# A change to a kernel

A Trainium2 kernel in raw Bass. Each change is traced through the code before it is run; then its result is given, and at the end why.

## The inputs

The reference program's inputs, by name, type and shape:

~~~text
L0_attn_x: float32 [2, 1024, 128]
L0_attn_w_qkv: float32 [128, 3072]
L0_attn_w_out: float32 [1024, 128]
L0_attn_b_out: float32 [128]
L0_attn_logit_scale: float32 [16, 1, 1]
L0_ffn_Wr: float32 [128, 8]
L0_ffn_W1: float32 [8, 128, 512]
L0_ffn_b1: float32 [8, 512]
L0_ffn_W2: float32 [8, 512, 128]
L0_ffn_b2: float32 [8, 128]
L0_c: float32 [2, 128]
L0_wmod: float32 [128, 768]
L1_attn_w_qkv: float32 [128, 3072]
L1_attn_w_o: float32 [1024, 128]
L1_attn_log_p: float32 [16, 1, 1]
L1_attn_log_a: float32 [16, 1, 1]
L1_attn_w1: float32 [32, 32]
L1_attn_b1: float32 [32]
L1_attn_w2: float32 [32, 16]
L1_attn_b2: float32 [16]
L1_ffn_router_weight: float32 [32, 128]
L1_ffn_e_score_correction_bias: float32 [32]
L1_ffn_gate_up_proj: float32 [32, 128, 128]
L1_ffn_down_proj: float32 [32, 128, 64]
L1_ffn_shared_gate: float32 [256, 128]
L1_ffn_shared_up: float32 [256, 128]
L1_ffn_shared_down: float32 [128, 256]
L1_c: float32 [2, 128]
L1_wmod: float32 [128, 768]
~~~

## The kernel

This version passes the check below. Parts that the changes do not touch are left out, as marked.

~~~python
from contextlib import ExitStack
import concourse.bass as bass
import numpy as np
from concourse import mybir
F32 = mybir.dt.float32
F16 = mybir.dt.float16
U32 = mybir.dt.uint32
ALU = mybir.AluOpType
ACT = mybir.ActivationFunctionType
AX = mybir.AxisListType
P = 128
B = 2
N = 1024
D = 128
H = 16
DH = 64
NT = N // P
# ... lines 18 to 26 left out
class Core:
# ... lines 28 to 35 left out
    def signals(self, names):
        out = []
        for n in names.split():
            if n not in self.named:
                self.named[n] = self.ctx.enter_context(self.nc.semaphore(n))
            out.append(self.named[n])
        return out
# ... lines 43 to 50 left out
def modulation(core, X, ident, tri, ones, expo, mod, gate, rows):
    nc, ins = core.nc, core.ins
    cond_in, rest_in, ones_made, condT_ready, modulated, act_step, dve_step = core.signals(
# ... lines 54 to 135 left out
def layer_norm(core, X, xT, ident, expo, shift, scale, bias_row=None, loads=None):
    nc = core.nc
    summed, averaged, centered, squared, sq_summed, powered, normed, biased, xhatT, evac = core.signals(
# ... lines 139 to 199 left out
def project_qkv(core, layer, b, xT, w_qkv, qT, kT, V, ident, extra, q_dram=None,
                load=None, weights=None, q_stored=None, qs=None):
    nc = core.nc
    (x_copied, q_made, k_made, v_made, v_out, squared_q, squared_k, dve_step, inverted, rooted, product,
     q_ready, k_ready, qT_made, kT_made, qT_out, kT_out, q_copied) = core.signals(
        "x_copied q_made k_made v_made v_out squared_q squared_k dve_step inverted rooted product "
        "q_ready k_ready qT_made kT_made qT_out kT_out q_copied")
    core.clear_signals()
    with ExitStack() as c:
# ... lines 209 to 229 left out
        if layer == 1:
            @block.gpsimd
            def _(pool):
                pool.sem_inc(q_ready, 1)
                pool.sem_inc(k_ready, 1)
# ... lines 235 to 279 left out
        def _(act):
# ... lines 281 to 284 left out
            def root(t, j):
                act.wait_ge(inverted, 2 * t + j + 1)
# ... lines 287 to 318 left out
            act.sem_inc(v_out, 2)
            act.sem_inc(kT_out, 2)
# ... lines 321 to 326 left out
        def _(dve):
            def normalize(t, j, first):
# ... lines 329 to 334 left out
                if j == 0:
                    nc.vector.reciprocal(rn[j][:, :], rn[j][:, :]).then_inc(dve_step, 1)
                    dve.wait_ge(dve_step, 5 * t + 3)
                    nc.vector.tensor_tensor(rn[j][:, :], rn[j][:, :], extra[:, :], op=ALU.mult).then_inc(inverted, 1)
                else:
                    nc.vector.reciprocal(rn[j][:, :], rn[j][:, :]).then_inc(inverted, 1)
# ... lines 341 to 362 left out
            def tile(t, first, last):
                step = normalize if layer == 0 else rotate
                step(t, 0, first)
# ... lines 366 to 368 left out
                step(t, 1, first)
            copy_x(0)
            if layer == 0:
                dve.sem_inc(q_ready, 1)
                dve.sem_inc(k_ready, 1)
# ... lines 374 to 377 left out
            if layer == 1:
                i = TILES[0]
# ... lines 380 to 385 left out
def cosine_attention(core, b, X, qT, kT, V, w_out, ones, room, gate, loads=None):
    nc = core.nc
    (s_made, exp_made, acc_step, sum_made, inv_made, pv_made, oT_out, y_made, y_scaled, x_done) = core.signals(
        "s_made exp_made acc_step sum_made inv_made pv_made oT_out y_made y_scaled x_done")
    core.clear_signals()
    RING, KB = 5, N // P
    groups = [(half, a) for half in range(N // BANK) for a in range(NP)]
    steps = [(g, kb) for g in range(len(groups)) for kb in range(KB)]
    Y_AT = 14
    with ExitStack() as c:
# ... lines 396 to 400 left out
        S = [core.psum(c, "ca_s", 2 * BANK) for _ in range(2)]
# ... lines 402 to 405 left out
        def added(n):
            g, kb = steps[n]
# ... lines 408 to 413 left out
        def _(pe):
            def scores(n):
                g, kb = steps[n]
# ... lines 417 to 424 left out
            def values(n):
                g, kb = steps[n]
                half, a = groups[g]
                pe.wait_ge(exp_made, n + 1)
                if kb == 0 and g >= 2:
                    pe.wait_ge(oT_out, g - 1)
# ... lines 431 to 433 left out
                last.then_inc(pv_made, 1)
# ... lines 435 to 442 left out
            def project(half):
                pe.wait_ge(oT_out, NP * (half + 1))
# ... lines 445 to 451 left out
                last.then_inc(y_made, 1)
            for n in range(0, len(steps) + 2, 2):
                if n < len(steps):
# ... lines 455 to 461 left out
                if n == len(steps) // 2 + Y_AT:
# ... lines 463 to 466 left out
        def _(act):
            for n, (g, kb) in enumerate(steps):
                act.wait_ge(s_made, n + 1)
                if n >= RING:
                    act.wait_ge(pv_made, n - RING + 1)
# ... lines 472 to 475 left out
        def _(dve):
            def accumulate(n):
                g, kb = steps[n]
# ... lines 479 to 485 left out
            def invert(g, part):
                at = slice(part * BANK // 2, (part + 1) * BANK // 2)
                if part == 0:
                    dve.wait_ge(sum_made, g + 1)
                    if g:
                        dve.wait_ge(oT_out, g)
                nc.vector.reciprocal(inv[:, at], sums[:, at]).then_inc(inv_made, 1)
            def normalize(g):
                half, a = groups[g]
                dve.wait_ge(inv_made, 2 * g + 2)
                dve.wait_ge(pv_made, KB * g + KB)
                nc.vector.tensor_tensor(oT[:, a, half * BANK:(half + 1) * BANK], O[g % 2][:, :], inv[:, :], op=ALU.mult).then_inc(oT_out, 1)
            def residual(half):
                dve.wait_ge(y_made, half + 1)
                if half:
                    dve.wait_ge(x_done, half)
# ... lines 502 to 505 left out
                nc.vector.tensor_tensor(rows, rows, yg[:, :, :], op=ALU.add).then_inc(x_done, 1)
            for n, (g, kb) in enumerate(steps):
# ... lines 508 to 513 left out
                if n == len(steps) // 2 + Y_AT + 7:
# ... lines 515 to 526 left out
        at = 0
# ... lines 528 to 578 left out
def first_experts(core, X, xT, ident, tri, ones, gate_fm, m0, slot_x, slot_y, router_in, experts_in, slots_zeroed, kerple, raw, second, second_dram, raw_in, second_stored):
    nc, ins = core.nc, core.ins
    kerple_in, par, b1k, b2k, w1k, kron1, kron2, hid_tab, score_tab = kerple
    (banked, banked_out, kerple_act, kerple_dve, tab_made, multiplied, logits_made, act_step, dve_step, pick_made, counts_made, spread_made, back_made, rows_made, gate_rows_made, b1_in,
     index_made, scattered0, scattered1, xs_in0, xs_in1, xs_in2, xs_in3, turned, turned_out, h_made, g_made,
     y_made, y_copied, y_stored0, y_stored1, y0_in, y1_in0, y1_in1, y1_in2, y1_in3, mixed) = core.signals(
        "banked banked_out kerple_act kerple_dve tab_made multiplied logits_made act_step dve_step pick_made counts_made spread_made back_made rows_made gate_rows_made b1_in "
        "index_made scattered0 scattered1 xs_in0 xs_in1 xs_in2 xs_in3 turned turned_out h_made g_made "
        "y_made y_copied y_stored0 y_stored1 y0_in y1_in0 y1_in1 y1_in2 y1_in3 mixed")
# ... lines 588 to 593 left out
    with ExitStack() as c:
# ... lines 595 to 629 left out
        def _(sp):
# ... lines 631 to 633 left out
            for k in range(TOP0):
# ... lines 635 to 639 left out
                if k == 0:
                    sp.wait_ge(banked_out, sum(copies))
# ... lines 642 to 663 left out
        def _(pe):
# ... lines 665 to 690 left out
            for n, (src, _) in enumerate(batches):
                if n >= 2:
                    pe.wait_ge(banked_out, sum(copies[:n - 1]))
# ... lines 694 to 698 left out
            for to, lo, hi in table:
                last = nc.tensor.matmul(to[:, 0:hi - lo], w1k[0:64, :], hid_tab[0:64, lo:hi], start=True, stop=True)
            last.then_inc(multiplied, 1)
            def turn(i):
                k, j = divmod(i, NB)
                pe.wait_ge(xs_in[2 * k + (4 * j + 3) // (NC // 2)], 16)
                if i < 2:
                    pe.wait_ge(banked_out, sum(copies))
# ... lines 707 to 720 left out
            def down(n, part):
# ... lines 722 to 729 left out
                if part == 2:
                    last.then_inc(y_made, 1)
# ... lines 732 to 745 left out
        def _(act):
# ... lines 747 to 764 left out
            for u in range(NU * FC):
                n, f = divmod(u, FC)
                act.wait_ge(h_made, u + 1)
                if n >= 2:
                    act.wait_ge(y_made, n - 1)
                nc.scalar.activation(G[u % GRING][:, :], Hp[u % 2][:, 0:CAP0], ACT.Gelu, bias=m0.b1[:, n % E0, f:f + 1]).then_inc(g_made, 1)
        @block.vector
        def _(dve):
# ... lines 773 to 792 left out
            def choose(k):
# ... lines 794 to 798 left out
                nc.vector.sem_inc(pick_made, 1)
            def place_rows(k):
# ... lines 801 to 814 left out
                nc.vector.sem_inc(index_made, 1)
# ... lines 816 to 831 left out
            nc.vector.sem_inc(index_made, 1)
# ... lines 833 to 838 left out
            for of, lo, hi in table:
                nc.vector.tensor_scalar(hid_tab[:, lo:hi], of[:, 0:hi - lo], b1k[:, 0:1], None, op0=ALU.add).then_inc(kerple_dve, 1)
            dve.wait_ge(experts_in, 48)
            made = 0
            for n in range(NU + 1):
# ... lines 844 to 848 left out
                if n >= 1:
                    x = (n - 1) % E0
                    base = m0.b2[:, x * D:(x + 1) * D]
                    dve.wait_ge(y_made, n)
                    nc.vector.tensor_tensor(ys[n - 1][:, :, :], Yp[(n - 1) % 2][:, 0:3 * D].rearrange("p (c d) -> p c d", d=D),
                                            base.unsqueeze(1).to_broadcast([P, 3, D]), op=ALU.add).then_inc(y_copied, 1)
# ... lines 855 to 866 left out
def add_transposed(nc, dve, X, Y, yT, back, gate_fm, y_out, yT_made, x_done):
# ... lines 868 to 871 left out
    for j in range(T // BANK):
        dve.wait_ge(yT_made, j + 1)
        rows = X[:, 4 * j:4 * j + 4, :]
        nc.vector.tensor_tensor(rows, rows, back[j][:, :].rearrange("p (t d) -> p t d", d=D), op=ALU.add).then_inc(x_done, 1)
# ... lines 876 to 883 left out
def second_experts(core, X, xT, wts_dram, ident, tri, ones, gate_fm, router, loaded, second, second_in):
    nc = core.nc
    guT, dnT, rwT, sgT, suT, sdT = second.guT, second.dnT, second.rwT, second.sgT, second.suT, second.sdT
    (logits_made, act_step, dve_step, pick_made, counts_made, w_made, wT_made, wT_out, stored,
     sg_made, su_made, s_silu, s_copied, s_prod, s_down,
     wb_in0, wb_in1, g_made, u_made, g_cut, u_cut, u_scaled, silu_made, prod_made, down_made, y_out, yT_made, x_done) = core.signals(
        "logits_made act_step dve_step pick_made counts_made w_made wT_made wT_out stored "
        "sg_made su_made s_silu s_copied s_prod s_down "
        "wb_in0 wb_in1 g_made u_made g_cut u_cut u_scaled silu_made prod_made down_made y_out yT_made x_done")
# ... lines 893 to 897 left out
    with ExitStack() as c:
# ... lines 899 to 1030 left out
        def _(dve):
# ... lines 1032 to 1039 left out
            then(nc.vector.tensor_tensor(v[:, :, :], score[:, :, :], router.bias[:, :].unsqueeze(1).to_broadcast([P, TT, E1]), op=ALU.add))
            for t in range(TT):
                nc.vector.max(top[:, t, :], v[:, t, :]).then_inc(dve_step, 1)
            done += TT
            dve.wait_ge(dve_step, done)
            eighth = top[:, :, TOP1 - 1:TOP1].to_broadcast([P, TT, E1])
            then(nc.vector.tensor_tensor(gt[:, :, :], v[:, :, :], eighth, op=ALU.is_gt))
            then(nc.vector.tensor_tensor(eq[:, :, :], v[:, :, :], eighth, op=ALU.is_equal))
            then(nc.vector.tensor_reduce(room[:, :], gt[:, :, :], axis=AX.X, op=ALU.add))
            then(nc.vector.tensor_scalar(room[:, :], room[:, :], -1.0, float(TOP1), op0=ALU.mult, op1=ALU.add))
            then(nc.vector.tensor_tensor_scan(flat(rk), router.reset_e[:, :], flat(eq), 0.0, op0=ALU.mult, op1=ALU.add))
            then(nc.vector.tensor_tensor(rk[:, :, :], rk[:, :, :], wide(room), op=ALU.is_le))
            then(nc.vector.tensor_tensor(eq[:, :, :], eq[:, :, :], rk[:, :, :], op=ALU.mult))
            then(nc.vector.tensor_tensor(byt(OH), eq[:, :, :], gt[:, :, :], op=ALU.add))
            nc.vector.sem_inc(pick_made, 1)
            then(nc.vector.tensor_tensor(w[:, :, :], score[:, :, :], byt(OH), op=ALU.mult))
            then(nc.vector.tensor_reduce(s[:, :], w[:, :, :], axis=AX.X, op=ALU.add))
            then(nc.vector.tensor_scalar(s[:, :], s[:, :], 1e-20, None, op0=ALU.add))
            then(nc.vector.reciprocal(r[:, :], s[:, :]))
            then(nc.vector.tensor_tensor(w[:, :, :], w[:, :, :], wide(r), op=ALU.mult))
            dve.wait_ge(counts_made, 1)
            then(nc.vector.tensor_copy(flat(TO), pst[:, :]))
            then(nc.vector.tensor_tensor_scan(flat(RK), router.reset_t[:, :], flat(TO), 0.0, op0=ALU.mult, op1=ALU.add))
            then(nc.vector.tensor_tensor(flat(RK), flat(RK), flat(TO), op=ALU.subtract))
            then(nc.vector.tensor_tensor(flat(RK), flat(RK), psc[:, :], op=ALU.add))
            then(nc.vector.tensor_scalar(flat(RK), flat(RK), float(CAP1), 2.5, op0=ALU.is_le, op1=ALU.mult))
            then(nc.vector.tensor_tensor(w[:, :, :], w[:, :, :], byt(RK), op=ALU.mult))
            nc.vector.sem_inc(w_made, 1)
            dve.wait_ge(s_prod, SHARED)
            for n, (m, j) in enumerate(units):
                dve.wait_ge(g_made, n + 1)
                if n >= R:
                    dve.wait_ge(silu_made, n - R + 1)
                nc.vector.tensor_scalar(g[n % R][:, :], Gp[n % R][:, :], LIMIT, None, op0=ALU.min).then_inc(g_cut, 1)
                dve.wait_ge(u_made, n + 1)
                if n >= R:
                    dve.wait_ge(prod_made, n - R + 1)
                nc.vector.tensor_scalar(u[n % R][:, :], Up[n % R][:, :], LIMIT, -LIMIT, op0=ALU.min, op1=ALU.max).then_inc(u_cut, 1)
                dve.wait_ge(u_cut, n + 1)
                dve.wait_ge(wb_in[m % 2], 32 * (m // 2 + 1))
                nc.vector.tensor_tensor(u[n % R][:, :], u[n % R][:, :], WB[m % 2][:, j * BANK:(j + 1) * BANK],
                                        op=ALU.mult).then_inc(u_scaled, 1)
                dve.wait_ge(u_scaled, n + 1)
                dve.wait_ge(silu_made, n + 1)
                if n >= R:
                    dve.wait_ge(down_made, n - R + 1)
                else:
                    dve.wait_ge(s_down, SHARED)
                nc.vector.tensor_tensor(h[n % R][:, :], u[n % R][:, :], a[n % R][:, :], op=ALU.mult).then_inc(prod_made, 1)
            dve.wait_ge(down_made, len(units))
            add_transposed(nc, dve, X, Y, yT, Gp + Up, gate_fm, y_out, yT_made, x_done)
NG = 16
QA, QQ = 2, 4
ORIGIN = N
TABLE = ORIGIN + P
HID = 2 * H
QR = P // NG
TILES = [i for m in range(NT // 2) for i in (NT // 2 - 1 - m, NT // 2 + m)]
ROW = N + P
def load_kerple(core, sp, loaded, par, b1, b2, w1k, kron1, kron2, hid_tab, score_tab):
    nc, ins = core.nc, core.ins
    w1, w2 = ins["L1_attn_w1"], ins["L1_attn_w2"]
    with nc.allow_non_contiguous_dma(reason="a few small weights"):
        for q in range(QQ):
            cols = slice(HID * q, HID * (q + 1))
            for a in range(QA):
                lo = 64 * a + H * q
                sp.dma_start(kron1[lo:lo + H, cols], w1[0:H, :]).then_inc(loaded, 16)
            sp.dma_start(w1k[H * q:H * (q + 1), cols], w1[H:2 * H, :]).then_inc(loaded, 16)
            sp.dma_start(kron2[cols, H * q:H * (q + 1)], w2).then_inc(loaded, 16)
            sp.dma_start(b1[cols, :], ins["L1_attn_b1"].rearrange("(m a) -> m a", a=1)).then_inc(loaded, 16)
        for r in range(P // H):
            rows = slice(H * r, H * (r + 1))
            sp.dma_start(par[rows, 0:1], ins["L1_attn_log_p"].rearrange("h a c -> h (a c)")).then_inc(loaded, 16)
            sp.dma_start(par[rows, 1:2], ins["L1_attn_log_a"].rearrange("h a c -> h (a c)")).then_inc(loaded, 16)
            sp.dma_start(b2[rows, 0:1], ins["L1_attn_b2"].rearrange("(h a) -> h a", a=1)).then_inc(loaded, 16)
    sp.dma_start(hid_tab[:, :], ins["const_dist"]).then_inc(loaded, 16)
    sp.dma_start(score_tab[:, :], ins["const_mask"]).then_inc(loaded, 16)
def refined_attention(core, b, X, arena, kT, V, w_out, ident, gate, qs, q_stored, q_dram, kron1, kron2, hid_tab, score_tab, spare):
    nc = core.nc
# ... lines 1120 to 1128 stand in the diff
    HG = NG // 2
    chunks = [[(at, min(BANK, length[k] - at), min(4, BANK // min(BANK, length[k] - at))) for at in range(0, length[k], BANK)]
              for k in range(NT)]
    def width(k, g):
        m = chunks[k][-1][2]
        return TILES[k] * P + QR * (g // m * m + m)
    units = [(k, g, m, at, min(w, width(k, g) - at)) for k in range(NT) for g4 in range(0, NG, 4)
             for at, w, m in chunks[k] for g in range(g4, g4 + 4, m)]
    U = len(units)
    of_tile = [[n for n, u in enumerate(units) if u[0] == k] for k in range(NT)]
    entries = [(k, f, at, min(w, width(k, HG * f + HG - 1) - at), pair) for k in range(NT) for f in range(2)
               for at, w, m in chunks[k] for pair in ((0, 4), (1, 5), (2, 6), (3, 7))]
    J = len(entries)
    entry0 = [sum(x[0] < k for x in entries) for k in range(NT + 1)]
    needs = [max(j for j, x in enumerate(entries) if (x[0], x[1], x[2]) == (k, g // HG, at)) for k, g, m, at, w in units]
    sizes = [(4, 4, 5, 3) if length[k] > 6 * P else (4, 4, 4, 4) if length[k] > BANK else (7, 6, 3) if length[k] > 2 * P else (10, 6) if length[k] > P else (NG,)
             for k in range(NT)]
    behind = [LAG + (4 if length[k] > BANK else 5 if length[k] > P else 6) for k in range(NT)]
    steps, unit_step, ends, turns, value_blocks, o_at, y_at = [], [], {}, [], [], [], []
    entry = 0
    entry_step = []
    def add_entry():
        nonlocal entry
# ... lines 1152 to 1171 stand in the diff
        for size in sizes[k]:
            hi = lo + size
            last = unit_step[max(n for n in of_tile[k] if units[n][1] < hi)]
            ends[last] = (k, lo, hi)
            rate = 2 if hi == NG else 1
            begin = max(begin, last + behind[k] + 2)
            pieces = [(k, g, c) for g in range(lo, hi) for c in range(0, length[k] // P, 4)]
            turns += [(begin + i // rate, *x) for i, x in enumerate(pieces)]
            begin = turns[-1][0] + 1
            lo = hi
        blocks = [(begin + jb // 3, k, jb) for jb in range(length[k] // P)]
        value_blocks += blocks
        o_at.append(blocks[-1][0])
        y_at.append(o_at[-1] + 1)
    END = max(y_at) + 2
    turns_before = [sum(x[1] < k for x in turns) for k in range(NT + 1)]
    at_step = lambda m, kind: steps[m][1] if m < len(steps) and steps[m] and steps[m][0] == kind else None
    spread_at = {max(entry_step[entry0[k]] - 3, entry_step[entry0[k] - 1] + 1): k for k in range(1, NT)}
    zeroed = [(k, g) for k, g, m, at, w in units if at + w == width(k, g) for g in range(g, g + m) if width(k, g) < length[k]]
    refined_at = {m + LAG: n for n, m in enumerate(unit_step)}
    with ExitStack() as c:
        work = core.sbuf(c, "work", [P, SLOTS, N])
        own = core.sbuf(c, "stage", [P, 2 * BANK])
        stage = (own, spare)
        mx = core.sbuf(c, "mx", [P, 2, 2, NG])
        nmax = core.sbuf(c, "nmax", [P, 2, NG])
        esum = core.sbuf(c, "esum", [P, 2, NG])
        yg = core.sbuf(c, "yg", [P, D])
        PS = core.psum(c, "ps", 8 * BANK)
        bank = lambda n: PS[:, n * BANK:(n + 1) * BANK]
        block = c.enter_context(nc.Block())
        rows = arena[:, :].rearrange("p (g j) -> p g j", g=NG)
        def F(n):
            k, g, m, at, w = units[n]
            return rows[:, g:g + m, base[k] + at:base[k] + at + w]
        row = lambda k, g: rows[:, g, base[k]:base[k] + width(k, g)]
        hs = lambda n: work[:, n % SLOTS, :]
        oT = lambda k: rows[:, HG:HG + NP, base[k]:base[k] + P]
        front = [m for m in range(len(steps)) if steps[m]]
        place = {m: i for i, m in enumerate(front)}
        hp = lambda m, a: bank(2 * (place[m] % 2) + a)
        rp = bank(4)
        z = lambda t: bank(5 + t % 3)
        O = lambda half: bank(6 + half)
        y = bank(5)
        @block.sync
        def _(sp):
            sp.wait_ge(q_stored, 16 * NT * (b + 1))
            for j, (k, f, at, w, pair) in enumerate(entries):
                if j == entry0[k] and k:
# ... lines 1222 to 1229 stand in the diff
                for x, a in enumerate(pair):
                    sp.dma_start(rows[a:a + P - NP + 1:NP, HG * f:HG * f + HG, base[k] + at:base[k] + at + w],
                                 stage[j % 2][:, x * BANK:x * BANK + w]).then_inc(f_in[j % 2], 16)
        @block.tensor
        def _(pe):
            def scores(m, j):
                k, f, at, w, pair = entries[j]
                if place[m] >= 2:
                    pe.wait_ge(hp_read, 2 * (place[m] - 1))
                if j == entry0[k] and k:
                    pe.wait_ge(q_spread, 2 * k)
                for x, a in enumerate(pair):
                    last = nc.tensor.matmul(hp(m, x)[:, 0:w], qs[:, a, f, :], kT[:, a, at:at + w], start=True, stop=True)
                last.then_inc(s_made, 1)
            def hidden(m, n):
                k, g, groups, at, w = units[n]
                if place[m] >= 2:
                    pe.wait_ge(hp_read, 2 * (place[m] - 1))
                if n == 0 or needs[n] > max(needs[:n]):
                    for s in range(2):
                        landed = (needs[n] + 2 - s) // 2
                        if landed:
                            pe.wait_ge(f_in[s], 32 * landed)
                for a in range(QA):
                    half = slice(64 * a, 64 * a + 64)
                    last = nc.tensor.matmul(hp(m, a)[:, 0:groups * w].rearrange("p (g w) -> p g w", g=groups), kron1[half, :],
                                            F(n)[half, :, :], start=True, stop=True)
                last.then_inc(h_made, 1)
            def refine(n):
                w = units[n][2] * units[n][4]
                pe.wait_ge(gelu_made, n + 1)
                if n:
                    pe.wait_ge(f_made, n)
                for a in range(QA):
                    last = nc.tensor.matmul(rp[64 * a:64 * a + 64, 0:w], kron2[:, 0:64], hs(n)[:, a * BANK:a * BANK + w],
                                            start=True, stop=True)
                last.then_inc(r_made, 1)
            def transpose(t):
                _, k, g, c0 = turns[t]
                pe.wait_ge(p_normed, NG * k + g + 1)
                pe.wait_ge(padded, sum(x <= (k, g) for x in zeroed))
                if t >= 3:
                    pe.wait_ge(z_out, t - 2)
                if k and t < turns_before[k] + 3:
                    pe.wait_ge(oT_out, 2 * k)
                    pe.wait_ge(x_step, k)
                for c in range(c0, min(c0 + 4, length[k] // P)):
                    at = base[k] + c * P
                    last = nc.tensor.transpose(z(t)[:, (c - c0) * P:(c - c0 + 1) * P], rows[:, g, at:at + P], ident[:, :])
                last.then_inc(z_made, 1)
            def values(k, jb):
                if jb == 0:
                    pe.wait_ge(z_out, turns_before[k + 1])
                blocks = length[k] // P
                at = base[k] + jb * P
                for h in range(H):
                    j = h // 2
# ... lines 1287 to 1294 stand in the diff
                    last = nc.tensor.matmul(y[:, 0:D], oT(k)[:, j, :], w_out[:, j, :], start=(j == 0), stop=(j == NP - 1))
                last.then_inc(y_made, 1)
            for m in range(END):
                if at_step(m, "H") is not None:
                    hidden(m, at_step(m, "H"))
                if at_step(m, "S") is not None:
                    scores(m, at_step(m, "S"))
                if m in refined_at:
                    refine(refined_at[m])
                for step, k, jb in value_blocks:
                    if step == m:
                        values(k, jb)
                for t in range(len(turns)):
                    if turns[t][0] == m:
                        transpose(t)
                if m in y_at:
                    project(y_at.index(m))
        @block.scalar
        def _(act):
            def gelu(m, n):
                w = units[n][2] * units[n][4]
                act.wait_ge(hp_read, 2 * (place[m] + 1))
                h2 = hs(n).rearrange("p (a w) -> p a w", a=QA)[:, :, 0:w]
                nc.scalar.activation(h2, h2, ACT.Gelu).then_inc(gelu_made, 1)
            def exponential(k, g):
                act.wait_ge(max_made, NG * k + g + 1)
                nc.scalar.activation(row(k, g), row(k, g), ACT.Exp, bias=nmax[:, k % 2, g:g + 1],
                                     accum_out=esum[:, k % 2, g:g + 1]).then_inc(p_made, 1)
            def transposed_out(t):
                _, k, g, c0 = turns[t]
                blocks = min(4, length[k] // P - c0)
                act.wait_ge(z_made, t + 1)
                at = base[k] + c0 * P
                nc.scalar.activation(rows[:, g, at:at + blocks * P].rearrange("p (c h r) -> p c h r", h=H, r=QR),
                                     z(t)[:, 0:blocks * P].rearrange("p (c r h) -> p c h r", h=H, r=QR), ACT.Copy).then_inc(z_out, 1)
            def heads_out(k):
                act.wait_ge(pv_made, k + 1)
                if k:
                    act.wait_ge(y_made, k)
                nc.scalar.activation(oT(k)[:, 0:4, :], O(0).rearrange("p (j q) -> p j q", q=P), ACT.Copy).then_inc(oT_out, 1)
            for m in range(END):
                if at_step(m, "H") is not None:
                    gelu(m, at_step(m, "H"))
                for t in range(len(turns)):
                    if turns[t][0] == m:
                        transposed_out(t)
                if m - LAG - 1 in ends:
                    k, lo, hi = ends[m - LAG - 1]
                    for g in range(lo, hi):
                        exponential(k, g)
                if m in o_at:
                    heads_out(o_at.index(m))
        @block.gpsimd
        def _(pool):
            def add_kerple(n):
                k, g0, m, at, w = units[n]
                pool.wait_ge(h_made, n + 1)
                for g in range(g0, g0 + m):
                    end = base[k] + at + w
                    if (k, g) in zeroed and at + w == width(k, g):
                        nc.gpsimd.memset(rows[:, g, end:base[k] + length[k]], 0.0).then_inc(padded, 1)
                    start = ORIGIN - (TILES[k] * P + QR * g) + at
                    f = rows[:, g, base[k] + at:end]
                    last = nc.gpsimd.tensor_tensor(f, f, score_tab[:, start:start + w], op=ALU.add)
                last.then_inc(kerple_added, 1)
            for m in range(END):
                if at_step(m, "H") is not None:
                    add_kerple(at_step(m, "H"))
        @block.vector
        def _(dve):
            max_steps = 0
            def score_out(m, j):
                k, w = entries[j][0], entries[j][3]
                dve.wait_ge(s_made, j + 1)
                if k and j == entry0[k]:
                    dve.wait_ge(q_spread, 2 * k)
                if j >= 2:
                    dve.wait_ge(f_in[j % 2], 32 * (j // 2))
                pieces = lambda t: t.rearrange("p (x w) -> p x w", x=2)[:, :, 0:w]
                at = 2 * BANK * (place[m] % 2)
                nc.vector.tensor_scalar(pieces(stage[j % 2][:, :]), pieces(PS[:, at:at + 2 * BANK]), DH ** -0.5, None,
                                        op0=ALU.mult).then_inc(hp_read, 2)
            def spread(k):
                dve.wait_ge(q_in, 16 * k)
                dve.wait_ge(s_made, entry0[k])
                for e in range(2):
                    r = slice(DH * e, DH * e + DH)
                    nc.vector.tensor_copy(qs[r, :, :, :].rearrange("p a f (r s g) -> p (a f r) s g", s=2, g=HG)[:, :, e, :],
                                          stage[0][r, :].rearrange("p (x g) -> p x g", g=HG)).then_inc(q_spread, 1)
            def hidden(m, n):
                k, g, groups, at, w = units[n]
                dve.wait_ge(h_made, n + 1)
                if n >= SLOTS:
                    dve.wait_ge(r_made, n - SLOTS + 1)
                for a in range(QA):
                    for i in range(groups):
                        start = ORIGIN - (TILES[k] * P + QR * (g + i) + QR // QA * a) + at
                        last = nc.vector.tensor_tensor(hs(n)[:, a * BANK + i * w:a * BANK + i * w + w], hp(m, a)[:, i * w:i * w + w],
                                                       hid_tab[:, start:start + w], op=ALU.add)
                    last.then_inc(hp_read, 1)
            def refined(n):
                k, g, groups, at, w = units[n]
                dve.wait_ge(r_made, n + 1)
                dve.wait_ge(kerple_added, n + 1)
                for i in range(groups):
                    f = rows[:, g + i, base[k] + at:base[k] + at + w]
                    last = nc.vector.tensor_tensor_reduce(out=f, in0=rp[:, i * w:i * w + w], in1=f, scale=1.0, scalar=2 * NEG,
                                                          op0=ALU.add, op1=ALU.max,
                                                          accum_out=mx[:, k % 2, int(at > 0), g + i:g + i + 1])
                last.then_inc(f_made, 1)
            def maxima(m):
                nonlocal max_steps
                k, lo, hi = ends[m]
                gs = slice(lo, hi)
                dve.wait_ge(f_made, at_step(m, "H") + 1)
                if length[k] > BANK:
                    nc.vector.tensor_tensor(mx[:, k % 2, 0, gs], mx[:, k % 2, 0, gs], mx[:, k % 2, 1, gs], op=ALU.max).then_inc(max_step, 1)
                    max_steps += 1
                    dve.wait_ge(max_step, max_steps)
                nc.vector.tensor_scalar(nmax[:, k % 2, gs], mx[:, k % 2, 0, gs], -1.0, None, op0=ALU.mult).then_inc(max_made, hi - lo)
            def invert(k, lo, hi):
                dve.wait_ge(p_made, NG * k + hi)
                nc.vector.reciprocal(esum[:, k % 2, lo:hi], esum[:, k % 2, lo:hi]).then_inc(inverted, hi - lo)
                dve.wait_ge(inverted, NG * k + hi)
            def normalize(k, g):
                nc.vector.tensor_scalar(row(k, g), row(k, g), esum[:, k % 2, g:g + 1], None, op0=ALU.mult).then_inc(p_normed, 1)
            def heads_out(k):
                dve.wait_ge(pv_made, k + 1)
                if k:
                    dve.wait_ge(y_made, k)
                nc.vector.tensor_copy(oT(k)[:, 4:8, :], O(1).rearrange("p (j q) -> p j q", q=P)).then_inc(oT_out, 1)
            def residual(k):
                dve.wait_ge(y_made, k + 1)
                if k:
                    dve.wait_ge(x_done, k)
                nc.vector.tensor_tensor(yg[:, :], y[:, 0:D], gate[:, b, :], op=ALU.mult).then_inc(x_step, 1)
                dve.wait_ge(x_step, k + 1)
                x = X[:, TILES[k] + b * NT, :]
                nc.vector.tensor_tensor(x, x, yg[:, :], op=ALU.add).then_inc(x_done, 1)
            for m in range(END):
                if at_step(m, "H") is not None:
                    hidden(m, at_step(m, "H"))
                if at_step(m, "S") is not None:
                    score_out(m, at_step(m, "S"))
                if m - 1 in y_at:
                    residual(y_at.index(m - 1))
                if m in refined_at:
                    refined(refined_at[m])
                    if m - LAG in ends:
                        maxima(m - LAG)
                for part in range(2):
                    for last, (k, lo, hi) in ends.items():
                        if last + behind[k] + part == m:
                            middle = (lo + hi + 1) // 2
                            if part == 0:
                                invert(k, lo, hi)
                            for g in range(lo, middle) if part == 0 else range(middle, hi):
                                normalize(k, g)
                if m in o_at:
                    heads_out(o_at.index(m))
                if m + 1 in spread_at:
                    spread(spread_at[m + 1])
def host_constants():
    reset = np.ones((1, E1 * TT), np.float32)
    reset[:, ::TT] = 0.0
    reset_e = np.ones((1, E1 * TT), np.float32)
    reset_e[:, ::E1] = 0.0
    behind = (np.arange(P) // H).reshape(P, 1) + ORIGIN - np.arange(TABLE)[None]
    freq = (np.float32(1.0) / np.float32(10000.0) ** (np.arange(0, DH, 2, dtype=np.float32) / np.float32(DH))).astype(np.float32)
    angle = np.outer(np.arange(N, dtype=np.float32), freq).astype(np.float32)
    tiles = lambda t: np.ascontiguousarray(t.reshape(NT, P, DH // 2).transpose(1, 0, 2).astype(np.float32))
    return {
        "const_dist": np.abs(behind).astype(np.float32),
        "const_mask": np.where(behind < 0, NEG, 0.0).astype(np.float32),
        "const_cos": tiles(np.cos(angle)),
        "const_sin": tiles(np.sin(angle)),
        "const_reset_e": reset_e,
        "const_ident": np.eye(P, dtype=np.float32),
        "const_tri": np.triu(np.ones((P, P), np.float32)),
        "const_reset": reset,
        "const_trash": (HALF0 + np.arange(TT, dtype=np.float32).reshape(1, TT) * P
                        + np.arange(P, dtype=np.float32).reshape(P, 1)).astype(np.float32),
        "const_rev": np.arange(E0, 0, -1, dtype=np.float32)[None],
    }
def program(nc, ins, out, stages="01234"):
    with ExitStack() as ctx:
        core = Core(nc, ctx, ins)
        sb = lambda n, s: core.sbuf(ctx, n, s)
        kerple_in, weights_in, raw_in, q_stored, router_in, experts_in, slots_zeroed, router2_in, second_stored, second_in = (
            ctx.enter_context(nc.semaphore(n))
            for n in ("kerple_in", "weights_in", "raw_in", "q_stored", "router_in", "experts_in", "slots_zeroed", "router2_in", "second_stored", "second_in"))
        X = sb("X", [P, TT, D])
        xT = sb("xT", [P, T])
        ident = sb("ident", [P, P])
        expo = sb("expo", [P, 1])
        mod = sb("mod", [P, 2, 6, B])
        gate = sb("gate", [P, 2, B, D])
        tri, ones = sb("tri", [P, P]), sb("ones", [P, P])
        q_dram = nc.dram_tensor("queries", (P, NP, N), F32, kind="Internal").ap()
        wts_dram = nc.dram_tensor("expert_weights", (E1, T), F32, kind="Internal").ap()
        slot_x = [nc.dram_tensor(f"slot_rows_{k}", (HALF0 + T, D), F32, kind="Internal").ap() for k in range(TOP0)]
        slot_y = [nc.dram_tensor(f"slot_results_{k}", (HALF0, D), F32, kind="Internal").ap() for k in range(TOP0)]
        second_dram = nc.dram_tensor("second_weights", (P, SecondWeights.COLS), F32, kind="Internal").ap()
        zero = sb("zero", [P, D])
        kron1, kron2, w1k = sb("kron1", [P, P]), sb("kron2", [P, 64]), sb("w1k", [P, P])
        par, b2, b1 = sb("par", [P, 2]), sb("kb2", [P, 2]), sb("kb1", [P, 1])
        hid_tab, score_tab = sb("hid_tab", [P, TABLE]), sb("score_tab", [P, TABLE])
        kerple = (kerple_in, par, b1, b2, w1k, kron1, kron2, hid_tab, score_tab)
        with ExitStack() as c:
            sc = lambda n, s: core.sbuf(c, n, s)
            rows = sc("rows", [P, B, D])
            modulation(core, X, ident, tri, ones, expo, mod, gate, rows)
            if "0" in stages:
# ... lines 1508 to 1518 left out
                clipped, scaled, room_step, zero_made, zeroed = core.signals("clipped scaled room_step zero_made zeroed")
                core.clear_signals()
                with nc.Block() as block:
# ... lines 1522 to 1531 left out
                    def _(dve):
# ... lines 1533 to 1538 left out
                        pair = hscale[:, :].rearrange("p (a s) -> p a s", s=2)
                        nc.vector.tensor_tensor(room[:, :].unsqueeze(2), pair[:, :, 0:1], pair[:, :, 1:2], op=ALU.max).then_inc(room_step, 1)
# ... lines 1541 to 1603 left out
        stored, = core.signals("stored")
# ... lines 1605 to 1620 left out
~~~

## The check

Each version is built for the chip and then run in the instruction-level simulator with its race detector on. The run must end, and the outputs must be finite and agree with the reference within bounds. A version can fail by a data race, a semaphore race, a deadlock, NaN or inf, wrong values, a read of memory that it has not written, or a refusal by the build. The simulator fills memory that was never written with NaN and refuses most reads of bytes that still belong to an earlier tile.

## Change 1, to the kernel above

~~~diff
--- before.py
+++ after.py
@@ -1120,9 +1120,9 @@
     SLOTS, LAG = 6, 4
     f_in = core.signals("f_in0 f_in1")
     (q_in, q_spread, s_made, hp_read, h_made, gelu_made, r_made, padded, kerple_added, f_made, max_step,
-     max_made, p_made, inverted, p_normed, z_made, z_out, pv_made, oT_out, y_made, x_step, x_done) = core.signals(
+     max_made, p_made, inverted, p_normed, z_made, z_out, pv_made, oT_out, y_made, x_step, x_done, pv_block) = core.signals(
         "q_in q_spread s_made hp_read h_made gelu_made r_made padded kerple_added f_made max_step "
-        "max_made p_made inverted p_normed z_made z_out pv_made oT_out y_made x_step x_done")
+        "max_made p_made inverted p_normed z_made z_out pv_made oT_out y_made x_step x_done pv_block")
     core.clear_signals()
     length = [(i + 1) * P for i in TILES]
     base = [0 if k % 2 == 0 else ROW - length[k] for k in range(NT)]
@@ -1152,20 +1152,31 @@
         steps.append(("S", entry))
         entry_step.append(len(steps) - 1)
         entry += 1
-    def open_entries(k):
-        if entry and entry == entry0[k + 1] and entry < J and len(steps) < entry_step[-1] + 5:
-            return entry
-        return entry0[min(k + 2, NT)] if k < 1 or len(steps) > o_at[k - 1] else entry0[k + 1]
+    def freed_by(j):
+        K, f, at, w, pair = entries[j]
+        lo, hi = base[K] + at, base[K] + at + w
+        return max([jb for jb in range(TILES[K - 2] + 1) if base[K - 2] + jb * P < hi and base[K - 2] + (jb + 1) * P > lo], default=-1)
+    def may_add(k):
+        if entry == J or entries[entry][0] > k + 1:
+            return False
+        K, f = entries[entry][0:2]
+        if entry and entry == entry0[K] and len(steps) < entry_step[-1] + 5:
+            return False
+        if K < 2:
+            return True
+        if f:
+            return len(steps) > y_at[K - 2]
+        return len(steps) > max([step for step, kk, jb in value_blocks if kk == K - 2 and jb <= freed_by(entry)], default=-1)
     for k in range(NT):
         for n in of_tile[k]:
             while entry <= needs[n]:
-                if entry < open_entries(k - 1 if entries[entry][0] == k else k):
+                if may_add(k):
                     add_entry()
                 else:
                     steps.append(None)
             steps.append(("H", n))
             unit_step.append(len(steps) - 1)
-            if entry < open_entries(k):
+            if may_add(k):
                 add_entry()
         begin = y_at[-1] + 1 if k else 0
         lo = 0
@@ -1222,8 +1233,8 @@
                     sp.wait_ge(f_in[0], 32 * (j // 2))
                     sp.dma_start(stage[0][:, :].rearrange("p (a q) -> p a q", q=P),
                                  q_dram[:, :, TILES[k] * P:(TILES[k] + 1) * P]).then_inc(q_in, 16)
-                if j == entry0[k] and k >= 2:
-                    sp.wait_ge(pv_made, k - 1)
+                if k >= 2 and (j == entry0[k] or freed_by(j) > freed_by(j - 1)):
+                    sp.wait_ge(pv_block, sum(TILES[kk] + 1 for kk in range(k - 2)) + freed_by(j) + 1)
                 if f and k >= 2 and entries[j - 1][1] == 0:
                     sp.wait_ge(y_made, k - 1)
                 sp.wait_ge(hp_read, 2 * (place[entry_step[j]] + 1))
@@ -1287,8 +1298,9 @@
                     last = nc.tensor.matmul(O(j // 4)[DH * (h % 2):DH * (h % 2) + DH, (j % 4) * P:(j % 4 + 1) * P],
                                             V[:, jb, h, :], rows[:, :, at + QR * h:at + QR * (h + 1)],
                                             start=(jb == 0 and j % 4 == 0), stop=(jb == blocks - 1), skip_group_check=True)
+                last.then_inc(pv_block, 1)
                 if jb == blocks - 1:
-                    last.then_inc(pv_made, 1)
+                    pe.sem_inc(pv_made, 1)
             def project(k):
                 pe.wait_ge(oT_out, 2 * k + 2)
                 for j in range(NP):
~~~

### Trace

1. The diff in order.
- Signals hunk: adds the name `pv_block` to `core.signals` in `refined_attention`.
- Schedule hunk: `open_entries` goes; `freed_by(j)` and `may_add(k)` decide in which step a score entry is placed.
- Sync hunk: the wait `pv_made >= k - 1` before an entry's stores into `rows` becomes a wait on `pv_block`, repeated when `freed_by` grows.
- Tensor hunk: each `values(k, jb)` now ends in `last.then_inc(pv_block, 1)`. In the final block `last.then_inc(pv_made, 1)` becomes `pe.sem_inc(pv_made, 1)`. PSUM banks 6 and 7 (`O(0)`, `O(1)`) and `oT(k)` in `rows` depend on it.

2. The new semaphore: names and unpacked variables both gain `pv_block` at the end, so positions match. It is created before `core.clear_signals()`. One call to the function adds 4+5+3+6+2+7+1+8 = 36 increments, since TILES is [3,4,2,5,1,6,0,7].

3. Geometry: lengths are 512, 640, 384, 768, 256, 896, 128, 1024. With ROW = 1152 the bases are 0, 512, 0, 384, 0, 256, 0, 128. Does `freed_by` cover what an entry overwrites? For K=2, the f=0 entry has w = 2*128+64 = 320, so it covers [0,320) against tile 0's blocks [0,128), [128,256), [256,384), [384,512), and `freed_by` = 2. For K=3, the entry at 0 covers [384,896); tile 1's blocks start at 512, so jb 0 to 2 are hit. The entry at 512 starts at 896 and gives jb 4. For K=7, at=0 covers [128,640) against tile 5's [256,1152): jb 2. All touched columns of tile K-2 are named.

4. What of tile K-3? Tile 3's [384,512) also meets tile 0's last block. The wait value is `sum(TILES[kk] + 1 for kk in range(k - 2)) + freed_by(j) + 1`; for k=3, at=0 it is 4+2+1 = 7. Tile 0's four blocks come first on the tensor queue, and matmuls complete in program order, so 7 implies all four. Closed by the sum term.

5. The pool memset writes `rows[:, g, end:base[k] + length[k]]`, beyond the entry's `w`. For K=2, group 7 ends at 320 at the earliest of its unit width, and the memset stays inside [256,384), block 2, which is already waited for. It follows `h_made`, whose matmul waits for the landed entries. In general the trimmed width sits inside the last 128 columns, the same block `freed_by` found. This one holds.

6. f=1 entries also overwrite `oT(k-2)`, in groups 8 to 15. `if f and k >= 2 and entries[j - 1][1] == 0: sp.wait_ge(y_made, k - 1)` remains, and `y_made` comes from the projection's last matmul. At the first f=1 entry, `freed_by` falls back to a lower value than the previous entry, so no new wait is issued, but the higher one was already passed on the same queue. Ordered.

7. Could the schedule index badly? In `may_add(k)`, `entries[entry][0] > k + 1` rejects, so K-2 <= k-1, and `y_at` has k elements then. `entry == J` returns first. `freed_by` is called only with K >= 2, and in the sync block the `or` avoids `freed_by(j - 1)` at `entry0[k]`. The while loop appends `None` until `len(steps)` exceeds a fixed number, so it ends.

8. Deadlock? An entry of K at f=0 is placed in a step later than the `values` blocks it depends on; at f=1 it is later than `y_at[K-2]`. So the tensor queue has issued those matmuls before `scores` of that entry. `score_out(j)` waits for the stores of entry j-2, whose `pv_block` targets belong to earlier steps. `spread_at` is at least one step behind the preceding entry, and the five-step spacing is kept by `len(steps) < entry_step[-1] + 5`. `pv_block` targets increase to at most 20+7, below 36. No cycle appears in the printed lines.

9. Now `pv_made`. Before, the last matmul of the final block carried the increment. After:
`last.then_inc(pv_block, 1)`
`if jb == blocks - 1: pe.sem_inc(pv_made, 1)`
Between them there is no wait on `pv_block` and no drain. The Trainium skill's PSUM page says that a semaphore operation that stands alone runs on the sequencer, which only waits for earlier instructions to be dispatched; such an increment can fire while the matmul is in flight, and it is not a completion signal.

10. Who relies on `pv_made` for completion? First trip, k=0, jb=3: matmuls for h=0..15 are queued, h 0 to 7 into bank 6 and h 8 to 15 into bank 7, and then `pe.sem_inc` makes `pv_made` 1. The scalar engine passes `act.wait_ge(pv_made, k + 1)` and reads `O(0)`; the vector engine passes `dve.wait_ge(pv_made, k + 1)` and reads `O(1)`, which the final matmuls (j=7, both halves) are still writing. The TensorE queue is 64 deep, so the sixteen matmuls can all be queued when the increment fires.

11. Does another wait in `heads_out` close it? `if k: act.wait_ge(y_made, k)` is absent at k=0, and at k=1 it concerns tile 0's projection, issued before these matmuls. Nothing in `heads_out` waits on `pv_block`. The middle trip k=3 (6 blocks) and the last, k=7 (8 blocks), have the same shape.

12. A second exposure follows: `heads_out` writes `oT(k)` = `rows[:, 8:16, base[k]:base[k] + P]`, block 0 of tile k. With k=6 the only block is block 0, so its in-flight matmuls read the very bytes that the copy overwrites.

13. Are other lone increments in this kernel of the same kind? `nc.vector.sem_inc(pick_made, 1)` follows a `then(...)` whose definition is not printed, so it proves nothing about completion here. Removing `pv_made` from the sync queue itself is sound, because `pv_block` still sits on matmuls.

14. Weighing: column ranges, counts, schedule and new waits hold. The fault is the detached `pv_made`. The vector read of bank 7 and the scalar read of bank 6 in tile 0 are not ordered after the tensor writes; the `oT` write over `rows` is the later companion. The forecast is a data race on the PSUM output banks at the first `heads_out`. The remaining doubt is whether the builder's `sem_inc` on the tensor engine waits for completion, which the printed lines do not show.

Verdict before the run: it fails with a data race (chance of passing: 20 in 100).

### Result

The version failed with a data race.

~~~text
PsumBankConflict: PSUM bank conflict (core 0): Activation READ(ps_210) and the earlier PE WRITE(ps_210) both use PSUM bank 6, partitions 0-31, and nothing orders them: the earlier instruction is PE instruction #2453 and engine Activation is only synchronized with PE instructions through #2444.
Prior Instruction I-7411 :  PE Matmult out=[dt.float32@ps_210_set+3456:[[4096, 64], [1, 128]]] in=[dt.float32@arena_180_set+432:[[18432, 128], [1152, 16], [1, 8]], dt.float32@V_182_set+3456:[[8192, 128], [1, 64]]] start_tensor_calc=False stop_tensor_calc=True tile_size=(128, 64) tile_position=(0, 0) 
Current Instruction I-10391 : ACT Activation wait:S[pv_made]>=1 out=[dt.float32@arena_180_set+9216:[[18432, 128], [1152, 4], [1, 128]]] in=[dt.float32@ps_210_set+3072:[[4096, 128], [1, 512]], 0, 1, 0] func=ActivationFunctionType.Copy  update:S[oT_out]++1
~~~

## Trying a fix

Steps 9 and 10 found it: bank 6 is `O(0)`, `wait:S[pv_made]>=1` is `heads_out(0)`, and PE #2453 lies beyond #2444, the last ordered one. Both `heads_out` must wait for the cumulative matmul-attached `pv_block`; the lone increment then has no use.

~~~diff
--- before.py
+++ after.py
@@ -1300,6 +1300,4 @@
                                             start=(jb == 0 and j % 4 == 0), stop=(jb == blocks - 1), skip_group_check=True)
                 last.then_inc(pv_block, 1)
-                if jb == blocks - 1:
-                    pe.sem_inc(pv_made, 1)
             def project(k):
                 pe.wait_ge(oT_out, 2 * k + 2)
@@ -1341,5 +1339,5 @@
                                      z(t)[:, 0:blocks * P].rearrange("p (c r h) -> p c h r", h=H, r=QR), ACT.Copy).then_inc(z_out, 1)
             def heads_out(k):
-                act.wait_ge(pv_made, k + 1)
+                act.wait_ge(pv_block, sum(TILES[kk] + 1 for kk in range(k + 1)))
                 if k:
                     act.wait_ge(y_made, k)
@@ -1432,5 +1430,5 @@
                 nc.vector.tensor_scalar(row(k, g), row(k, g), esum[:, k % 2, g:g + 1], None, op0=ALU.mult).then_inc(p_normed, 1)
             def heads_out(k):
-                dve.wait_ge(pv_made, k + 1)
+                dve.wait_ge(pv_block, sum(TILES[kk] + 1 for kk in range(k + 1)))
                 if k:
                     dve.wait_ge(y_made, k)
~~~

`values(k, jb)` runs `TILES[k] + 1` times, so the sums are 4, 9, 12, 18, 20, 27, 28 and 36, each reached by tile k's last matmul. That orders both PSUM reads and the `oT` writes after all of its matmuls. No printed wait on `pv_made` remains in `refined_attention`. The totals match the increments, so no new deadlock appears. The remaining risk is an earlier DMA store into `rows` that the first race hid. Chance of passing: 86 in 100.

The patched version passed the check.

The run confirms that the patched version passes and that no further fault shows in the check; it was not run on a chip. The patch cures the fault and gives up nothing of the change: the early stores and their per-block waits stay. The vector-side hunk, for bank 7, was not tested alone, so it is not proven by itself. `pv_made` is still declared in `refined_attention`, unused, and could be removed.

## Why change 1 failed

The rule that decides the case is on the Trainium skill's PSUM page: an increment signals completion when the producing engine instruction carries it, or when a drain after that instruction does; a lone semaphore increment does not. Before the change, `last.then_inc(pv_made, 1)` stood on the final block's last matmul, and since matmuls complete in program order it covered every earlier one.

A chip can meet the fault too: the copy may read unfinished sums, and a TensorE write at the same time as a ScalarE read in one bank and quadrant raises `PSUM_COLLISION`.

The trace in hindsight. The forecast was right. Steps 9 to 11 decided it.

Step 6 is false for K=2, 4 and 6 in "falls back to a lower value": at K=2 the first f=1 entry covers [0,384) and gives 2, the same as before, and at K=4 and K=6 the value likewise stays at 1 and 0; no new wait follows either way.

The result settles the doubt in step 14: the checker does not take a lone `sem_inc` as completion. The vector read of bank 7 and step 12's `oT` overwrite at k=6 were not reported; the patched version has neither exposure, since both `heads_out` waits count increments carried by the matmuls.

To carry over. When a completion increment is moved from an engine instruction to a standalone `sem_inc`, check every engine that waits on it: unless a drain carries the increment, or a drain or the issuing engine's own wait for that instruction stands between the two, or another wait orders that engine after the instruction, it no longer knows that the instruction has finished its reads and writes.
